# A change to a kernel

A Trainium2 kernel in Tile. Each change is traced through the code before it is run; then its result is given, and at the end why.

## The inputs

From the reference program:

~~~python
kernel_name = 'mk_macaron_d1_jaxref_r8_0da64a'
_drawn_inputs = setup_inputs
def setup_inputs(seed: int=0):
    np.random.seed(seed)
    _w = jnp.asarray
    def _L0_attn_setup():
        import jax, jax.numpy as jnp
        import numpy as np
        BATCH, SEQ, D_EMBED, N_HEADS, D_HEAD = (1, 256, 128, 16, 64)
        MASK_VAL = 10000000000.0
        key = jax.random.key(seed)
        ks = jax.random.split(key, 5)
        s = 1.0 / np.sqrt(D_EMBED).astype(np.float32)
        return {'x': jax.random.normal(ks[0], (BATCH, SEQ, D_EMBED), jnp.float32), 'W_Q': jax.random.normal(ks[1], (N_HEADS, D_HEAD, D_EMBED), jnp.float32) * s, 'W_K': jax.random.normal(ks[2], (N_HEADS, D_HEAD, D_EMBED), jnp.float32) * s, 'W_V': jax.random.normal(ks[3], (N_HEADS, D_HEAD, D_EMBED), jnp.float32) * s, 'W_O': jax.random.normal(ks[4], (N_HEADS, D_EMBED, D_HEAD), jnp.float32) * s}
    _L0_attn_in = _L0_attn_setup()
    def _L0_ffn_setup():
        import jax, jax.numpy as jnp
        import numpy as np
        NEG_INF = jnp.float32(-1000000000.0)
        def _router(x, Wr, br, top_k=2):
            logits = jnp.einsum('bsd,de->bse', x, Wr) + br
            _, top_idx = jax.lax.top_k(logits, top_k)
            num_experts = logits.shape[-1]
            mask = jnp.any(top_idx[..., None] == jnp.arange(num_experts), axis=-2)
            sparse_logits = jnp.where(mask, logits, NEG_INF)
            weights = jax.nn.softmax(sparse_logits, axis=-1)
            return (weights, top_idx, mask)
        key = jax.random.key(seed)
        ks = jax.random.split(key, 8)
        B, S, D, E, H = (4, 256, 128, 8, 512)
        sd = 1.0 / np.sqrt(D)
        sh = 1.0 / np.sqrt(H)
        x = jax.random.normal(ks[0], (B, S, D), dtype=jnp.float32)
        Wr = jax.random.normal(ks[1], (D, E), dtype=jnp.float32) * sd
        br = jnp.zeros((E,), dtype=jnp.float32)
        W1 = jax.random.normal(ks[2], (E, D, H), dtype=jnp.float32) * sd
        b1 = jnp.zeros((E, H), dtype=jnp.float32)
        W2 = jax.random.normal(ks[3], (E, H, D), dtype=jnp.float32) * sh
        b2 = jnp.zeros((E, D), dtype=jnp.float32)
        return {'x': x, 'Wr': Wr, 'br': br, 'W1': W1, 'b1': b1, 'W2': W2, 'b2': b2}
    _L0_ffn_in = _L0_ffn_setup()
    _d = {'L0_attn_x': _L0_attn_in['x'], 'L0_attn_W_Q': _L0_attn_in['W_Q'], 'L0_attn_W_K': _L0_attn_in['W_K'], 'L0_attn_W_V': _L0_attn_in['W_V'], 'L0_attn_W_O': _L0_attn_in['W_O'], 'L0_ffn_Wr': _L0_ffn_in['Wr'], 'L0_ffn_br': _L0_ffn_in['br'], 'L0_ffn_W1': _L0_ffn_in['W1'], 'L0_ffn_b1': _L0_ffn_in['b1'], 'L0_ffn_W2': _L0_ffn_in['W2'], 'L0_ffn_b2': _L0_ffn_in['b2']}
    _x0 = _d['L0_attn_x']
    _d['L0_attn_x'] = jax.random.normal(jax.random.fold_in(jax.random.key(seed), 1), (8, 512, 128), dtype=_x0.dtype)
    del _x0
    return _d
def setup_inputs(seed=0):
    import zlib
    import numpy as np
    out = dict(_drawn_inputs(seed))
    spreads = {'L0_ffn_br': (0.0, 0.1), 'L0_ffn_b1': (0.0, 0.1), 'L0_ffn_b2': (0.0, 0.1)}
    factors = {}
    for name, (base, spread) in spreads.items():
        noise = np.random.default_rng([zlib.crc32(name.encode()), seed]).standard_normal(out[name].shape)
        drawn = base * np.exp(spread * noise) if base else spread * noise
        out[name] = jnp.asarray(drawn.astype(out[name].dtype))
    for name, factor in factors.items():
        out[name] = (out[name] * factor).astype(out[name].dtype)
    return out
~~~

## The kernel

This version passes the check below. Parts that the changes do not touch are left out, as marked.

~~~python
from contextlib import ExitStack, contextmanager, nullcontext
import concourse.bass as bass
import concourse.tile as tile
from concourse import bass_isa, mybir
from concourse._compat import with_exitstack
F32 = mybir.dt.float32
F16 = mybir.dt.float16
BF = mybir.dt.bfloat16
I32 = mybir.dt.int32
AF = mybir.ActivationFunctionType
ALU = mybir.AluOpType
AX = mybir.AxisListType
PSUM = bass.MemoryType.PSUM
DRAM = bass.MemoryType.DRAM
NB, SEQ, D = 8, 512, 128
NH, DH = 16, 64
NE, HID = 8, 512
TS = SEQ // 128
WCOLS = 4 * HID
# ... lines 20 to 23 left out
FIRST, LAST = 0, NB - 1
# ... lines 25 to 28 left out
def drain(steps):
    for _ in steps:
        pass
class Kernel:
    def __init__(self, ctx, tc, a):
        self.ctx, self.tc, self.nc, self.a = ctx, tc, tc.nc, a
        self.groups = 0
# ... lines 36 to 47 stand in the diff
        nc.gpsimd.memset(maskf, 0.0)
        nc.gpsimd.affine_select(
            out=maskf, in_=maskf, pattern=[[-1, 128]], compare_op=ALU.is_ge,
            fill=-(2.0 ** 100), base=0, channel_multiplier=1,
        )
        self.mask = c.tile([128, 512], BF, name="mask")
# ... lines 54 to 61 left out
        self.lowb = c.tile([128, 128], BF, name="lowb")
        nc.vector.tensor_copy(self.lowb, low)
        self.onesb = c.tile([128, 128], BF, name="onesb")
        nc.vector.memset(self.onesb, 1.0)
        self.center = c.tile([128, 128], F32, name="center")
# ... lines 67 to 71 left out
        self.onesp = c.tile([1, 128], F32, name="onesp")
# ... lines 73 to 86 left out
        self.jf = c.tile([24, 64], F32, name="jf")
        nc.vector.tensor_copy(self.jf, ji)
        pi = c.tile([24, 1], I32, name="pi")
        nc.gpsimd.iota(pi, pattern=[[0, 1]], base=0, channel_multiplier=1)
        self.later = c.tile([24, 2], F32, name="later")
        for k in range(2):
            nc.vector.tensor_scalar(
                self.later[:, k : k + 1], pi, float(NE * (k + 1)), -1.0, ALU.is_ge, ALU.mult
            )
# ... lines 96 to 101 stand in the diff
        nc.vector.tensor_scalar(
            self.pick, self.jf[:, 0:NE], self.pf, 1.0 / D, ALU.is_equal, ALU.mult
        )
    def warm_up(self):
        ps = self.mtile([128, 2 * D], "ps_0")
        for _ in range(20):
            self.nc.tensor.matmul(ps, lhsT=self.zero[:, 0:D], rhs=self.zero, start=True, stop=True)
    def pools(self):
        self.small = self.pool("small", 4)
        self.mid = self.pool("mid", 2)
        self.xp = self.pool("x", 5)
        self.rowp = self.pool("rows", 7)
        self.pm = self.pool("pm", 2, space=PSUM)
        self.psS = self.pool("psS", 2, space=PSUM)
        self.psH = self.pool("psH", 1, space=PSUM)
        self.psZ = self.pool("psZ", 2, space=PSUM)
        self.pyf = self.pool("pyf", 1, space=PSUM)
        self.routep = self.pool("routep", 1)
        self.top = self.pool("top", 1)
        self.bx = self.pool("bx", 2)
# ... lines 122 to 128 stand in the diff
        self.A = self.c.tile([128, 2, NH, D], F16, name="A")
        self.wv = self.c.tile([128, 2, NH * DH], F16, name="wvs")
        self.wo = self.c.tile([128, 2, 8, D], F16, name="wos")
        self.room = {
            k: self.dram.tile([max(8 * len(p) + NE - 1 for p in v) * 128, 2 * D], F16, name="xs" + k)
            for k, v in ROOM.items()
        }
    def mtile(self, shape, name):
        return self.pm.tile(shape, F32, name=name, tag="m")
    def rtile(self, shape, name):
        if self.wide:
            return self.mtile(shape, name)
        return self.psH.tile(shape, F32, name=name, tag="h")
    def all_max(self, cols, name):
        ar = self.c.tile([128, cols.shape[1]], F32, name=name + "ar")
        self.nc.gpsimd.partition_all_reduce(ar, cols, 128, bass_isa.ReduceOp.max)
        return ar
    def powers(self, m, p, r):
        nc = self.nc
        nc.vector.tensor_scalar(m, m, 2.0 ** -100, None, ALU.max)
        nc.vector.tensor_scalar(
            p.bitcast(I32), m.bitcast(I32), 0x7F800000, None, ALU.bitwise_and
        )
        nc.vector.reciprocal(r, p)
    def split(self, hi, lo, w, scale):
        nc = self.nc
        nc.scalar.activation(hi, w, AF.Copy, scale=scale)
        nc.vector.scalar_tensor_tensor(lo, w, scale, hi, ALU.mult, ALU.subtract)
    def load_x(self, b, again=False):
        t = self.xp.tile([128, TS, D], F32, name="x")
        src = self.x2d[b] if again else self.a["x"][b].rearrange("(t p) d -> p t d", p=128)
        self.nc.sync.dma_start(out=t, in_=src)
        self.x[b] = t
    def load_weights(self, st):
        nc, a = self.nc, self.a
        w = {}
        w["wr"] = st.tile([128, NE], F32, name="wr")
        w["br"] = st.tile([1, NE], F32, name="br")
        w["b1"] = st.tile([3 * NE, HID], F32, name="b1")
        w["b2"] = st.tile([3 * NE, D], F32, name="b2")
        nc.sync.dma_start(out=w["wr"], in_=a["Wr"])
        nc.sync.dma_start(out=w["br"], in_=a["br"])
        nc.sync.dma_start(out=w["b1"], in_=a["b1"].unsqueeze(0).to_broadcast([3, NE, HID]))
# ... lines 172 to 186 stand in the diff
        w["wq"] = st.tile([DH, NH, D], F32, name="wq")
        w["wk"] = st.tile([DH, NH, D], F32, name="wk")
        nc.sync.dma_start(out=w["wq"], in_=a["WQ"].rearrange("a h e -> h a e"))
        nc.sync.dma_start(out=w["wk"], in_=a["WK"].rearrange("a h e -> h a e"))
    def load_last_weights(self, st, w):
        nc, a = self.nc, self.a
        w["wv"] = st.tile([128, NH * DH], F32, name="wv", tag="w10")
        w["wo"] = st.tile([128, 8, D], F32, name="wo", tag="w11")
        nc.sync.dma_start(out=w["wv"], in_=a["WV"])
        nc.sync.dma_start(out=w["wo"], in_=a["WO"].rearrange("(g p) e -> p g e", p=128))
    def maximum(self, out, src):
        self.nc.vector.tensor_reduce(out, src, AX.X, ALU.max, apply_absolute_value=True)
    def third(self, k, parts, w):
        nc = self.nc
        nc.scalar.copy(parts, w)
        if k < 2:
            nc.vector.scalar_tensor_tensor(
                w, parts, self.later[:, k : k + 1], w, ALU.mult, ALU.add
# ... lines 205 to 314 stand in the diff
                h = 4 * g + j
                nc.tensor.matmul(
# ... lines 317 to 327 stand in the diff
        r = c.tile([128, 3], F32, name="r_a")
        self.powers(ar[:, 0:3], p, r)
        self.rho = c.tile([128, 1], F32, name="rho")
# ... lines 331 to 338 left out
        nc.vector.tensor_scalar(self.u_a, p[:, 2:3], 2.0 ** -8, rr, ALU.mult, ALU.mult)
        nc.vector.tensor_scalar(self.u_a, self.u_a, rr, None, ALU.mult)
        self.u_o = c.tile([128, 1], F32, name="u_o")
# ... lines 342 to 352 stand in the diff
        with self.tc.high_priority(offset=1500) if self.urgent else nullcontext():
            st = self.small.tile([128, n, 6], F32, name=f"bst{n}", bufs=3 if n == TS else 1)
            mv = self.small.tile([128, n, 2], F32, name=f"bmv{n}", bufs=3 if n == TS else 1)
            for i, b in enumerate(seqs):
                for t in range(TS):
                    nc.vector.bn_stats(st[:, TS * i + t, :], self.x[b][:, t, :])
            for t in range(n):
                nc.vector.bn_aggr(mv[:, t, :], st[:, t, :])
            v, r, t2 = (
                self.small.tile([128, n], F32, name=f"{k}{n}", bufs=3 if n == TS else 1)
                for k in ("lnv", "lnr", "lnt")
            )
            g = nc.vector if self.early else g
            g.tensor_scalar(v, mv[:, :, 1], EPS, None, ALU.add)
            g.tensor_scalar(
                r.bitcast(I32), v.bitcast(I32), -0.5, float(0x5F3759DF), ALU.mult, ALU.add
            )
            for _ in range(3):
                g.tensor_tensor(t2, r, r, ALU.mult)
                g.tensor_tensor(t2, t2, v, ALU.mult)
                g.tensor_scalar(t2, t2, -0.5, 1.5, ALU.mult, ALU.add)
                g.tensor_tensor(r, r, t2, ALU.mult)
            if shift:
                g.tensor_tensor(t2, v, r, ALU.mult)
                g.tensor_tensor(mv[:, :, 0], mv[:, :, 0], t2, ALU.subtract)
                g.tensor_scalar(r, r, 4.0, None, ALU.mult)
            else:
                g.tensor_tensor(r, r, self.rho.to_broadcast([128, n]), ALU.mult)
        return {
            b: (mv[:, TS * i : TS * i + TS, 0:1], r[:, TS * i : TS * i + TS])
            for i, b in enumerate(seqs)
        }
    def norm(self, b, st):
        nc, x, g = self.nc, self.x[b], self.nc.gpsimd
        mean, r = st[b]
        with self.tc.high_priority(offset=1500) if self.urgent else nullcontext():
            xn = self.mid.tile([128, TS, D], F32, name="xn")
# ... lines 390 to 400 left out
    def enter(self, piece, i, b, st=None):
        nc = self.nc
        xn = self.norm(b, st or self.stats([b], shift=True))
        rows = self.rowp.tile([128, TS, 2, D], F16, name="rows")
        piece["rows"].append(rows)
        nc.scalar.copy(rows[:, :, 0, :], xn)
        e = nc.vector if self.early else nc.gpsimd
        e.tensor_tensor(rows[:, :, 1, :], xn, rows[:, :, 0, :], ALU.subtract)
        xt = self.mid.tile([128, TS, 2, D], F16, name="xrt", bufs=3)
        self.last_enter = nc.sync.dma_start_transpose(
            xt.rearrange("p t l d -> p (t l) d"), rows.rearrange("p t l d -> p (t l d)")
        ).ins
        piece["xrt", i] = xt
    def logits(self, piece, i, b):
        nc, xt = self.nc, piece["xrt", i]
        ps = self.rtile([128, TS, NE], "ps_r")
        for t in range(TS):
            for k, (wl, xl) in enumerate(((0, 0), (1, 0), (0, 1))):
                nc.tensor.matmul(
                    ps[:, t, :], lhsT=xt[:, t, xl, :], rhs=self.wr[:, wl, :],
                    start=(k == 0), stop=(k == 2),
                )
        nc.vector.tensor_scalar(
            piece["logits"][:, TS * i : TS * i + TS, :], ps, self.u_r, None, ALU.mult
        )
    def open_piece(self, seqs, name):
        T = TS * len(seqs)
        nblk = 2 * T + NE - 1
        lp = self.routep
        piece = {
            "seqs": seqs, "T": T, "nblk": nblk, "rows": [], "name": name,
            "logits": lp.tile([128, T, NE], F32, name="lg" + name),
# ... lines 433 to 435 left out
            "sel": lp.tile([3 * NE, nblk], BF, name="sel" + name),
# ... lines 437 to 441 left out
    def clear(self, k, first, last):
        r = self.room[k][first * 128 : last * 128, :].rearrange("(p r) c -> p r c", p=128)
        self.nc.sync.dma_start(
            out=r, in_=self.zero.unsqueeze(1).to_broadcast([128, last - first, 2 * D])
        )
    def behind(self, ins):
        return nullcontext() if ins is None else self.tc.issue_after(ins)
    def top_two(self, L, T):
        nc, tp = self.nc, self.top
        shape = [128, T, NE]
        r8 = self.r8.unsqueeze(1).to_broadcast(shape)
        m = [tp.tile([128, T], F32, name=f"tm{k}") for k in range(2)]
        oh = [tp.tile(shape, F32, name=f"oh{k}") for k in range(2)]
        v = tp.tile(shape, F32, name="tv")
        iv = tp.tile([128, T], F32, name="ti")
        src = L
        for k in range(2):
            nc.vector.tensor_reduce(m[k], src, AX.X, ALU.max)
            nc.vector.tensor_tensor(v, src, m[k].unsqueeze(2).to_broadcast(shape), ALU.is_equal)
            nc.vector.tensor_tensor(v, v, r8, ALU.mult)
            nc.vector.tensor_reduce(iv, v, AX.X, ALU.max)
            nc.vector.tensor_tensor(oh[k], r8, iv.unsqueeze(2).to_broadcast(shape), ALU.is_equal)
            if k == 0:
# ... lines 465 to 471 stand in the diff
        ex = tp.tile([128, 3, T], F32, name="ex")
        nc.vector.tensor_tensor(ex[:, 0, :], m[0], mm, ALU.subtract)
        nc.vector.tensor_tensor(ex[:, 1, :], m[1], mm, ALU.subtract)
        nc.vector.tensor_scalar(ex[:, 2, :], mm, -1.0, NEG, ALU.mult, ALU.add)
        nc.scalar.activation(ex, ex, AF.Exp)
        den = tp.tile([128, T], F32, name="tden")
# ... lines 478 to 498 stand in the diff
            pool, tag = ((self.psS, "s"), (self.psZ, "z"))[n // 2 % 2]
            hps = pool.tile([128, 512], F32, name="hps", tag=tag)
            for k, (wl, xl) in enumerate(PAIRS):
                nc.tensor.matmul(
                    hps, lhsT=w[:, wl * 512 + q * 128 : wl * 512 + q * 128 + 128],
# ... lines 504 to 513 stand in the diff
        for n in range(count):
            if n + 2 < count:
                h[n + 2] = first(n + 2)
            e, q = divmod(n, 4)
            w = weights(e)
            if q == 0:
# ... lines 520 to 526 stand in the diff
            for t in range(TS):
                for k, (wl, hl) in enumerate(PAIRS):
                    c = 1024 + wl * 512 + q * 128
                    nc.tensor.matmul(
                        y[:, t, :], lhsT=h[n][:, hl, t * 128 : t * 128 + 128],
                        rhs=w[:, c : c + 128], start=False, stop=(q == 3 and k == 2 and t == TS - 1),
# ... lines 533 to 552 stand in the diff
                    i, before.name,
                    mybir.DependencyInfo(
                        mybir.DependencyClass.NoSync, mybir.DependencyReason.DATA
                    ),
                    reason="in_order",
                )
            self.queued[i.engine] = i
    def dispatch(self, piece):
        nc, tc = self.nc, self.tc
        T, nblk, L = piece["T"], piece["nblk"], piece["logits"]
        tp = self.top
        shape = [128, T, NE]
        m, oh, r8 = self.top_two(L, T)
        M = tp.tile([128, T + 1, NE], BF, name="tM")
        nc.vector.tensor_tensor(M[:, 0:T, :], oh[0], oh[1], ALU.add)
        nc.vector.memset(M[:, T, :], 0.0)
        yield
        ps = self.rtile([128, T + 1, NE], "ps_k")
        nc.tensor.matmul(ps, lhsT=self.lowb, rhs=M, start=True, stop=False)
# ... lines 572 to 581 left out
        wide = nb.unsqueeze(1).to_broadcast([128, NE, NE])
# ... lines 583 to 585 left out
        v = tp.tile(shape, F32, name="tv")
        R = tp.tile(shape, F32, name="tl2")
        nc.vector.tensor_tensor(R, ps[:, 0:T, :], base.unsqueeze(1).to_broadcast(shape), ALU.add)
        pf = tp.tile([128, T, 2], F32, name="pf")
        for k in range(2):
            nc.vector.tensor_tensor(v, oh[k], R, ALU.mult)
            nc.vector.tensor_reduce(pf[:, :, k], v, AX.X, ALU.add)
        nc.vector.tensor_copy(piece["pos"], pf)
        ti = tp.tile([128, NE, NE], F32, name="ttri2")
        nc.vector.tensor_tensor(ti, self.tri, wide, ALU.mult)
        incl = tp.tile([128, NE], F32, name="incl")
        nc.vector.tensor_reduce(incl, ti, AX.X, ALU.add)
        K = 3 * NE
        ge = tp.tile([K, nblk, NE], BF, name="ge")
        nc.vector.tensor_tensor(
            ge, self.jf[:, 0:nblk].unsqueeze(2).to_broadcast([K, nblk, NE]),
            incl[0:K, :].unsqueeze(1).to_broadcast([K, nblk, NE]), ALU.is_ge,
        )
        ef = tp.tile([K, nblk], F32, name="ef")
# ... lines 605 to 612 stand in the diff
        yield from self.dispatch(piece)
        yield
        group = f"scatter{self.groups}"
        self.groups += 1
        for t in range(T):
            for k in range(2):
                ins = nc.gpsimd.indirect_dma_start(
# ... lines 620 to 624 left out
                ins = ins.ins
                tc.declare_no_dep(ins, group=group, reason="the rows written are distinct")
                tc.add_to_no_dep_group(group, ins)
            yield
    def fetch(self, piece, j):
# ... lines 630 to 646 left out
        wt = self.bw.tile([128, WCOLS], F16, name="wt")
        ins = nc.sync.dma_start(
# ... lines 649 to 656 left out
        wt, xt, c = piece["wt", j], piece["xt", j // 4], j % 4 * 128
        hps = (self.psS if self.wide else self.psH).tile(
            [128, 4, 128], F32, name="hps", tag="s" if self.wide else "h"
        )
# ... lines 661 to 674 left out
    def blocks(self, piece):
        nc = self.nc
        nblk = piece["nblk"]
        drain(piece["send"])
# ... lines 679 to 711 left out
    def combine(self, piece, i, b, t):
        nc, x = self.nc, self.x[b]
        drain(piece["work"])
# ... lines 715 to 749 left out
        self.tp = self.pool("tp", 3)
    def attn_in(self, b):
        nc = self.nc
        xn = self.norm(b, self.stats([b], shift=False))
        rows = self.mid.tile([128, 2, TS, D], F16, name="arow")
        nc.scalar.copy(rows[:, 0], xn)
        e = nc.vector if self.early else nc.gpsimd
        last = e.tensor_tensor(rows[:, 1], xn, rows[:, 0], ALU.subtract)
        xt = self.ap.tile([128, 2, SEQ], F16, name="axt")
        nc.sync.dma_start_transpose(
            xt.rearrange("p l (t d) -> p (l t) d", d=128), rows.rearrange("p l t d -> p (l t d)")
        )
        return {"b": b, "xt": xt, "last": last.ins}
# ... lines 763 to 770 left out
        ps = self.mtile([128, 512], "ps_v")
# ... lines 772 to 777 left out
        ps = ps.rearrange("p (h d) -> p h d", d=DH)
# ... lines 779 to 782 left out
        ps = self.mtile([128, 512], "ps_y")
# ... lines 784 to 799 left out
        ps = self.psS.tile([128, 512], F32, name="ps_s", tag="s")
# ... lines 801 to 870 left out
    def attn_out(self, s, i):
        nc, b = self.nc, s["b"]
        ps = self.mtile([128, D], "ps_o")
        n = 0
        for half in range(2):
            for c in range(4):
                for wl, zl in PAIRS:
                    nc.tensor.matmul(
                        ps, lhsT=s["zT", half][:, i, zl * 4 + c, :],
# ... lines 880 to 884 left out
        nc.vector.scalar_tensor_tensor(
            x[:, i, :], ps, self.u_o, x[:, i, :], ALU.mult, ALU.add
# ... lines 887 to 889 left out
    def run(self):
        nc = self.nc
        self.early = True
        self.wide = True
# ... lines 894 to 896 left out
        p1 = [self.open_piece(s, f"a{i}") for i, s in enumerate(FFN1)]
        p2 = [self.open_piece(s, f"b{i}") for i, s in enumerate(FFN2)]
        where1 = {b: (p, i) for p in p1 for i, b in enumerate(p["seqs"])}
        where2 = {b: (p, i) for p in p2 for i, b in enumerate(p["seqs"])}
        where2[LAST] = None
# ... lines 902 to 942 stand in the diff
        for h in range(2):
            self.project(seqs[0], h)
        self.early = False
        self.wide = False
        N = NB * 8
        events, paced = [], []
        def at(t, f, *args):
            events.append((t, f, args))
        def pace(gen, units, t0, t1):
            paced.append([gen, units, t0, t1, 0])
        def tick(t):
            events.sort(key=lambda e: e[0])
            while events and events[0][0] <= t:
                _, f, args = events.pop(0)
# ... lines 957 to 971 left out
        def enter(p, i, b):
            with self.behind(self.pool_gate):
                self.enter(p, i, b)
# ... lines 975 to 1037 left out
        for i, b in enumerate(p2[2]["seqs"]):
            drain(self.finish(p2[2], i, b))
        for t in range(TS):
            self.attn_out(seqs[LAST], t)
        self.early = True
        ends["rows"].clear()
        self.enter(ends, 0, LAST)
        self.logits(ends, 0, LAST)
        wts = {}
        def fetched(e):
            if e not in wts:
                wts[e] = self.bw.tile([128, WCOLS], F16, name="wt")
                with self.behind(self.wdma[-1]):
                    nc.sync.dma_start(out=wts[e], in_=self.wd[e])
            return wts[e]
# ... lines 1053 to 1059 stand in the diff
        nc.sync.dma_start(
            out=self.a["out"][LAST].rearrange("(t p) d -> p t d", p=128), in_=self.x[LAST]
        )
@with_exitstack
def macaron(ctx: ExitStack, tc: tile.TileContext, a):
    Kernel(ctx, tc, a).run()
def kernel(**inputs):
    import numpy as np
    import concourse.bacc as bacc
    from concourse.bass_utils import run_bass_kernel_spmd
    i = {k: np.asarray(v) for k, v in inputs.items()}
    host = {
# ... lines 1072 to 1074 left out
        "WV": i["L0_attn_W_V"].reshape(NH * DH, D).T,
# ... lines 1076 to 1095 left out
~~~

## The check

Each version is built for the chip and then run in the instruction-level simulator with its race detector on. The run must end, and the outputs must be finite and agree with the reference within bounds. A version can fail by a data race, a semaphore race, a deadlock, NaN or inf, wrong values, a read of memory that it has not written, or a refusal by the build. The simulator fills memory that was never written with NaN and refuses most reads of bytes that still belong to an earlier tile. Tile gives a tile its slot at its first write; tiles of one tag take their slots in the order in which the code first writes them, while other ready work may be reordered; a deadlock over slots is found when the kernel is built.

## Change 1, to the kernel above

~~~diff
--- before.py
+++ after.py
@@ -36,12 +36,16 @@
         self.wdma = []
         self.pool_gate = None
         self.queued = {}
+        self.pulse = []
     def pool(self, name, bufs, **kw):
         return self.ctx.enter_context(self.tc.tile_pool(name=name, bufs=bufs, **kw))
     def constants(self):
         nc = self.nc
         c = self.pool("const", 1)
         self.c = c
+        self.lift = c.tile([128, 2], F32, name="lift")
+        nc.vector.memset(self.lift[:, 0:1], 2.0 ** 3)
+        nc.vector.memset(self.lift[:, 1:2], 2.0 ** 12)
         self.zero = c.tile([128, 2 * D], F16, name="zero")
         nc.vector.memset(self.zero, 0.0)
         maskf = c.tile([128, 128], F32, name="maskf")
@@ -96,6 +100,14 @@
         nc.vector.tensor_scalar(pi, pi, NE - 1, None, ALU.bitwise_and)
         self.pf = c.tile([24, 1], F32, name="pf")
         nc.vector.tensor_copy(self.pf, pi)
+        nc.vector.tensor_scalar(pi, pi, NE - 2, None, ALU.bitwise_and)
+        pe = c.tile([24, 1], F32, name="pe")
+        nc.vector.tensor_copy(pe, pi)
+        self.pair = c.tile([24, NE // 2], F32, name="pair")
+        nc.vector.tensor_scalar(
+            self.pair, self.jf[:, 0:NE].rearrange("p (g k) -> p g k", k=2)[:, :, 0], pe, None,
+            ALU.is_equal,
+        )
         self.one_hot = c.tile([3 * NE, NE], BF, name="one_hot")
         nc.vector.tensor_scalar(self.one_hot, self.jf[:, 0:NE], self.pf, None, ALU.is_equal)
         self.pick = c.tile([3 * NE, NE], BF, name="pick")
@@ -122,7 +134,7 @@
         self.bw = self.pool("bw", 5)
         self.bh = self.pool("bh", 4)
         self.by = self.pool("by", 2)
-        self.gp = self.pool("gp", 4)
+        self.gp = self.pool("gp", 3)
         self.dram = self.pool("dram", 1, space=DRAM)
         self.x = {}
         self.x2d = self.dram.tile([NB, 128, TS, D], F32, name="x2d")
@@ -172,15 +184,13 @@
         nc.sync.dma_start(out=w["b2"], in_=a["b2"].unsqueeze(0).to_broadcast([3, NE, D]))
         w["w1"] = [st.tile([128, 2, HID], F32, name=f"w1{g}", tag=f"w1{g}") for g in range(4)]
         w["w2"] = [st.tile([128, 2, 4, D], F32, name=f"w2{g}") for g in range(4)]
-        for g in range(4):
-            e = slice(2 * g, 2 * g + 2)
-            nc.sync.dma_start(out=w["w1"][g], in_=a["W1"][e].rearrange("e d h -> d e h"))
-        self.load_w2(w, 0)
+        self.load_pair(w, 0)
         return w
-    def load_w2(self, w, g):
-        self.nc.sync.dma_start(
-            out=w["w2"][g],
-            in_=self.a["W2"][2 * g : 2 * g + 2].rearrange("e (q p) d -> p e q d", p=128),
+    def load_pair(self, w, g):
+        nc, a, e = self.nc, self.a, slice(2 * g, 2 * g + 2)
+        nc.sync.dma_start(out=w["w1"][g], in_=a["W1"][e].rearrange("e d h -> d e h"))
+        nc.sync.dma_start(
+            out=w["w2"][g], in_=a["W2"][e].rearrange("e (q p) d -> p e q d", p=128)
         )
     def load_more_weights(self, st, w):
         nc, a = self.nc, self.a
@@ -205,110 +215,101 @@
             )
     def bound(self, out, junk, w):
         return self.nc.scalar.activation(junk, w, AF.Abs, accum_out=out).ins
-    def scale(self, cols, name, lift, p, s):
-        nc = self.nc
-        ar = self.all_max(cols, name)
-        m = self.c.tile([128, 1], F32, name=name + "m")
-        nc.vector.tensor_reduce(m, ar, AX.X, ALU.max)
-        self.powers(m, p, s)
-        nc.vector.tensor_scalar(s, s, lift, None, ALU.mult)
-    def weights(self, st, w, ends):
+    def first_steps(self, st, w, ends):
         nc, c = self.nc, self.c
         self.wd = self.dram.tile([NE, 128, WCOLS], F16, name="wd")
-        wst = [st.tile([128, 2, WCOLS], F16, name=f"wst{g}") for g in range(4)]
-        mx = st.tile([128, 9], F32, name="mx")
-        mxr = st.tile([128, 1], F32, name="mxr")
-        s = c.tile([128, 3], F32, name="s_f")
-        p = c.tile([128, 3], F32, name="p_f")
-        b1 = st.tile([3 * NE, HID], BF, name="b1s")
+        w["st"] = [st.tile([128, 2, WCOLS], F16, name=f"wst{g}") for g in range(4)]
+        w["b1s"] = st.tile([3 * NE, HID], BF, name="b1s")
+        w["b1m"] = st.tile([128, 1], F32, name="b1m")
+        w["hot"] = [c.tile([3 * NE, 2], BF, name=f"hot{g}") for g in range(4)]
         self.b2 = c.tile([3 * NE, D], BF, name="b2s")
-        b2 = st.tile([3 * NE, D], BF, name="b2p")
-        self.wr = c.tile([128, 2, NE], F16, name="wrs")
-        self.u_r = c.tile([128, 1], F32, name="u_r")
-        nc.vector.memset(mx[:, 4:5], 0.0)
-        self.maximum(mx[0:NE, 4:5], w["b1"][0:NE])
-        self.third(0, b1, w["b1"])
+        self.u_y = c.tile([128, 4], F32, name="u_y")
+        s_y = c.tile([128, 4], F32, name="s_y")
+        w["sy"] = s_y
+        nc.vector.memset(w["b1m"], 0.0)
+        self.maximum(w["b1m"][0:NE, :], w["b1"][0:NE])
+        self.third(0, w["b1s"], w["b1"])
         self.enter(ends, 0, FIRST)
         for g in range(1, 4):
-            self.load_w2(w, g)
-        nc.vector.tensor_scalar(mx[0:NE, 4:5], mx[0:NE, 4:5], 1.0 / D, None, ALU.mult)
-        ps_r = self.mtile([128, NE], "ps_wr")
-        nc.tensor.matmul(ps_r, lhsT=self.center, rhs=w["wr"], start=True, stop=False)
-        nc.tensor.matmul(ps_r, lhsT=self.onesp, rhs=w["br"], start=False, stop=True)
-        self.third(1, b1, w["b1"])
-        self.third(2, b1, w["b1"])
-        def w1_bound(g):
-            self.maximum(mx[:, g : g + 1], w["w1"][g].rearrange("p e h -> p (e h)"))
-        def w2_bound(g):
-            self.bound(
-                mx[:, 5 + g : 6 + g], wst[g][:, 0, 1024:2048],
-                w["w2"][g].rearrange("p e q d -> p (e q d)"),
-            )
-        where = [(self.psS, "s"), (self.psS, "s"), (self.psZ, "z"), (self.psZ, "z"),
-                 (self.psH, "h"), (self.pyf, "y"), (self.pm, "m"), (self.psZ, "z")]
+            self.load_pair(w, g)
+        self.third(1, w["b1s"], w["b1"])
+        ps = self.mtile([128, NE], "ps_wr")
+        nc.tensor.matmul(ps, lhsT=self.center, rhs=w["wr"], start=True, stop=False)
+        nc.tensor.matmul(ps, lhsT=self.onesp, rhs=w["br"], start=False, stop=True)
+        mx = st.tile([128, 2], F32, name="mxr")
+        self.maximum(mx[:, 0:1], ps)
+        nc.vector.tensor_scalar(mx[:, 1:2], w["b1m"], 1.0 / D, None, ALU.mult)
+        self.third(2, w["b1s"], w["b1"])
+        m = self.all_max(mx, "r")
+        w["b1m"] = m[:, 1:2]
+        p = c.tile([128, 1], F32, name="p_r")
+        s = c.tile([128, 1], F32, name="s_r")
+        self.powers(m[:, 0:1], p, s)
+        nc.vector.tensor_scalar(s, s, 2.0 ** 5, None, ALU.mult)
+        self.u_r = c.tile([128, 1], F32, name="u_r")
+        nc.vector.tensor_scalar(self.u_r, p, 2.0 ** -7, None, ALU.mult)
+        self.wr = c.tile([128, 2, NE], F16, name="wrs")
+        self.split(self.wr[:, 0, :], self.wr[:, 1, :], ps, s)
+    def pair_weights(self, st, w, g):
+        nc, c, wst = self.nc, self.c, w["st"][g]
+        mx = st.tile([128, 2], F32, name="mx", bufs=2)
+        self.maximum(mx[:, 0:1], w["w1"][g].rearrange("p e h -> p (e h)"))
+        self.bound(mx[:, 1:2], wst[:, 0, 1024:2048], w["w2"][g].rearrange("p e q d -> p (e q d)"))
+        yield
         w1c = []
-        def center(e):
-            pool, tag = where[e]
-            ps = pool.tile([128, HID], F32, name="ps_w1", tag=tag)
+        for k in range(2):
+            ps = self.mtile([128, HID], "ps_w1")
             nc.tensor.matmul(
-                ps, lhsT=self.center, rhs=w["w1"][e // 2][:, e % 2, :], start=True, stop=False
+                ps, lhsT=self.center, rhs=w["w1"][g][:, k, :], start=True, stop=False
             )
             nc.tensor.matmul(
-                ps, lhsT=self.pick[:, e : e + 1].to_broadcast([3 * NE, 128]), rhs=b1,
-                start=False, stop=True,
+                ps, lhsT=self.pick[:, 2 * g + k : 2 * g + k + 1].to_broadcast([3 * NE, 128]),
+                rhs=w["b1s"], start=False, stop=True,
             )
             w1c.append(ps)
-        def w1_split(e):
-            we = wst[e // 2][:, e % 2]
-            self.split(we[:, 0:512], we[:, 512:1024], w1c[e], s[:, 0:1])
-        def w2_split(e):
-            we = wst[e // 2][:, e % 2]
+        m = self.all_max(mx, f"f{g}")
+        nc.vector.tensor_tensor(m[:, 0:1], m[:, 0:1], w["b1m"], ALU.max)
+        p = c.tile([128, 2], F32, name=f"p_f{g}")
+        s = c.tile([128, 2], F32, name=f"s_f{g}")
+        self.powers(m, p, s)
+        nc.vector.tensor_tensor(s, s, self.lift, ALU.mult)
+        yield
+        for k in range(2):
+            self.split(wst[:, k, 0:512], wst[:, k, 512:1024], w1c[k], s[:, 0:1])
+            if k == 0:
+                s_y = w["sy"][:, g : g + 1]
+                nc.vector.tensor_scalar(s_y, s[:, 0:1], 4.0, s[:, 1:2], ALU.mult, ALU.mult)
+                nc.vector.tensor_scalar(
+                    w["hot"][g], self.one_hot[:, 2 * g : 2 * g + 2], s_y[0 : 3 * NE, :], None,
+                    ALU.mult,
+                )
+                nc.vector.tensor_scalar(
+                    self.u_y[:, g : g + 1], p[:, 0:1], 2.0 ** -18, p[:, 1:2], ALU.mult, ALU.mult
+                )
+            yield
+        for k in range(2):
             self.split(
-                we[:, 1024:1536], we[:, 1536:2048],
-                w["w2"][e // 2][:, e % 2].rearrange("p q d -> p (q d)"), s[:, 1:2],
-            )
-            if e % 2 == 1:
-                g = e // 2
+                wst[:, k, 1024:1536], wst[:, k, 1536:2048],
+                w["w2"][g][:, k].rearrange("p q d -> p (q d)"), s[:, 1:2],
+            )
+            if k == 1:
                 self.last_wd = nc.sync.dma_start(
-                    out=self.wd[2 * g : 2 * g + 2].rearrange("e p c -> p e c"), in_=wst[g]
+                    out=self.wd[2 * g : 2 * g + 2].rearrange("e p c -> p e c"), in_=wst
                 ).ins
-        w1_bound(0)
-        self.maximum(mxr, ps_r)
-        self.scale(mxr, "r", 2.0 ** 5, p[:, 2:3], s[:, 2:3])
-        self.split(self.wr[:, 0, :], self.wr[:, 1, :], ps_r, s[:, 2:3])
-        nc.vector.tensor_scalar(self.u_r, p[:, 2:3], 2.0 ** -7, None, ALU.mult)
-        for e in range(7):
-            center(e)
-            if e % 2 == 1:
-                w1_bound(e // 2 + 1)
-        for k in range(3):
-            self.third(k, b2, w["b2"])
-        self.scale(mx[:, 0:5], "f0", 2.0 ** 3, p[:, 0:1], s[:, 0:1])
-        w2_bound(0)
-        w2_bound(1)
-        self.logits(ends, 0, FIRST)
-        for e in range(3):
-            w1_split(e)
-        center(7)
-        w2_bound(2)
-        w1_split(3)
-        w2_bound(3)
-        self.scale(mx[:, 5:9], "f1", 2.0 ** 12, p[:, 1:2], s[:, 1:2])
-        for e in range(4, 8):
-            w1_split(e)
-        self.u_y = c.tile([128, 1], F32, name="u_y")
-        nc.vector.tensor_scalar(
-            self.u_y, p[:, 0:1], 2.0 ** -18, p[:, 1:2], ALU.mult, ALU.mult
-        )
-        s_y = c.tile([128, 1], F32, name="s_y")
-        nc.vector.tensor_scalar(s_y, s[:, 0:1], 4.0, s[:, 1:2], ALU.mult, ALU.mult)
-        nc.vector.tensor_scalar(self.b2, b2, s_y[0 : 3 * NE, :], None, ALU.mult)
-        w2_split(0)
-        return [wst[e // 2][:, e % 2] for e in range(NE)], w2_split
+            yield
+    def pairs_done(self, w):
+        nc, K = self.nc, 3 * NE
+        v = self.c.tile([K, 4], F32, name="syv")
+        nc.vector.tensor_tensor(v, self.pair, w["sy"][0:K, :], ALU.mult)
+        self.s_y = self.c.tile([K, 1], F32, name="sye")
+        nc.vector.tensor_reduce(self.s_y, v, AX.X, ALU.add)
+        self.hot = self.c.tile([K, NE], BF, name="hot")
+        nc.vector.tensor_scalar(self.hot, self.one_hot, self.s_y, None, ALU.mult)
     def attn_weights(self, st, w):
         nc, c = self.nc, self.c
         A = [st.tile([128, 8, D], F32, name="A32", tag=f"w1{2 + g}") for g in range(2)]
         mx = st.tile([128, 6], F32, name="mx2")
+        self.load_last_weights(st, w)
         for g in range(4):
             ps = self.mtile([128, 4, D], "ps_a")
             for j in range(4):
@@ -317,11 +318,15 @@
                     ps[:, j, :], lhsT=w["wk"][:, h, :], rhs=w["wq"][:, h, :], start=True, stop=True
                 )
             nc.scalar.copy(A[g // 2][:, g % 2 * 4 : g % 2 * 4 + 4, :], ps)
+            yield
         for g in range(4):
             Ag = A[g // 2][:, g % 2 * 4 : g % 2 * 4 + 4]
             self.maximum(mx[:, 2 + g : 3 + g], Ag.rearrange("p h d -> p (h d)"))
+            if g % 2 == 1:
+                yield
         self.maximum(mx[:, 0:1], w["wv"])
-        self.maximum(mx[:, 1:2], w["wo"].rearrange("p g e -> p (g e)"))
+        self.bound(mx[:, 1:2], self.wo[:, 0], w["wo"].rearrange("p g e -> p (g e)"))
+        yield
         ar = self.all_max(mx, "a")
         nc.vector.tensor_reduce(ar[:, 2:3], ar[:, 2:6], AX.X, ALU.max)
         p = c.tile([128, 3], F32, name="p_a")
@@ -342,11 +347,17 @@
         nc.vector.tensor_scalar(
             self.u_o, p[:, 0:1], 2.0 ** -19, p[:, 1:2], ALU.mult, ALU.mult
         )
-        self.split(self.wv[:, 0], self.wv[:, 1], w["wv"], s[:, 0:1])
+        yield
         for g in range(2):
             h = slice(8 * g, 8 * g + 8)
             self.split(self.A[:, 0, h], self.A[:, 1, h], A[g], s[:, 2:3])
-        self.split(self.wo[:, 0], self.wo[:, 1], w["wo"], s[:, 1:2])
+            yield
+        self.split(self.wv[:, 0], self.wv[:, 1], w["wv"], s[:, 0:1])
+        yield
+        nc.scalar.activation(self.wo[:, 0], w["wo"], AF.Copy, scale=s[:, 1:2])
+        nc.gpsimd.tensor_scalar(w["wo"], w["wo"], s[:, 1:2], None, ALU.mult)
+        nc.gpsimd.tensor_tensor(self.wo[:, 1], w["wo"], self.wo[:, 0], ALU.subtract)
+        yield
     def stats(self, seqs, shift):
         nc, g = self.nc, self.nc.gpsimd
         n = TS * len(seqs)
@@ -465,7 +476,7 @@
                 src = tp.tile(shape, F32, name="tl2")
                 nc.vector.scalar_tensor_tensor(src, oh[0], -3e38, L, ALU.mult, ALU.add)
         return m, oh, r8
-    def shares(self, m, T, out):
+    def shares(self, m, oh, T, out):
         nc, tp = self.nc, self.top
         mm = tp.tile([128, T], F32, name="mm")
         nc.vector.tensor_scalar(mm, m[0], NEG, None, ALU.max)
@@ -478,21 +489,31 @@
         nc.vector.tensor_tensor(den, ex[:, 0, :], ex[:, 1, :], ALU.add)
         nc.vector.scalar_tensor_tensor(den, ex[:, 2, :], NE - 2.0, den, ALU.mult, ALU.add)
         nc.vector.reciprocal(den, den)
-        nc.vector.tensor_scalar(den, den, self.u_y, None, ALU.mult)
         for k in range(2):
-            nc.vector.tensor_tensor(out[:, :, k], ex[:, k, :], den, ALU.mult)
-    def dense(self, b, piece, weights):
+            nc.vector.tensor_tensor(ex[:, k, :], ex[:, k, :], den, ALU.mult)
+        if out is None:
+            return ex
+        v = tp.tile([128, T, NE], F32, name="tv")
+        u = tp.tile([128, T], F32, name="ti")
+        for k in range(2):
+            nc.vector.tensor_tensor(
+                v.rearrange("p t (g k) -> p t g k", k=2),
+                oh[k].rearrange("p t (g k) -> p t g k", k=2),
+                self.u_y.unsqueeze(1).unsqueeze(3).to_broadcast([128, T, 4, 2]), ALU.mult,
+            )
+            nc.vector.tensor_reduce(u, v, AX.X, ALU.add)
+            nc.vector.tensor_tensor(out[:, :, k], ex[:, k, :], u, ALU.mult)
+    def dense(self, b, piece, weights, hot):
         nc, x = self.nc, self.x[b]
         xt = piece["xrt", 0]
         m, oh, _ = self.top_two(piece["logits"], TS)
-        w2 = self.top.tile([128, TS, 2], F32, name="w2")
-        self.shares(m, TS, w2)
+        ex = self.shares(m, oh, TS, None)
         shape = [128, TS, NE]
-        wt = self.top.tile(shape, F32, name="wts")
+        share = self.top.tile(shape, F32, name="share")
         for k in range(2):
-            wide = w2[:, :, k : k + 1].to_broadcast(shape)
+            wide = ex[:, k, :].unsqueeze(2).to_broadcast(shape)
             nc.vector.tensor_tensor(oh[k], oh[k], wide, ALU.mult)
-        nc.vector.tensor_tensor(wt, oh[0], oh[1], ALU.add)
+        nc.vector.tensor_tensor(share, oh[0], oh[1], ALU.add)
         def first(n):
             e, q = divmod(n, 4)
             w = weights(e)
@@ -504,10 +525,11 @@
                     rhs=xt[:, :, xl, :], start=(k == 0), stop=(k == 2),
                 )
             h = self.bh.tile([128, 2, 512], F16, name="h")
-            nc.scalar.activation(h[:, 0, :], hps, AF.Relu)
-            nc.vector.scalar_tensor_tensor(
+            a = nc.scalar.activation(h[:, 0, :], hps, AF.Relu)
+            d = nc.vector.scalar_tensor_tensor(
                 h[:, 1, :], hps, 0.0, h[:, 0, :], ALU.max, ALU.subtract
             )
+            self.pulse.append((a.ins, d.ins))
             return h
         count = 4 * NE
         h = {n: first(n) for n in range(2)}
@@ -520,7 +542,7 @@
                 pool, tag = ((self.pyf, "y"), (self.psH, "h"))[e % 2]
                 y = pool.tile([128, TS, D], F32, name="yps", tag=tag)
                 nc.tensor.matmul(
-                    y, lhsT=self.one_hot[:, e : e + 1].to_broadcast([3 * NE, 128]),
+                    y, lhsT=hot(e).to_broadcast([3 * NE, 128]),
                     rhs=self.b2.unsqueeze(1).to_broadcast([3 * NE, TS, D]),
                     start=True, stop=False,
                 )
@@ -533,20 +555,35 @@
                     )
             del h[n]
             if q == 3:
-                for t in range(TS):
-                    nc.vector.scalar_tensor_tensor(
-                        x[:, t, :], y[:, t, :], wt[:, t, e : e + 1], x[:, t, :],
-                        ALU.mult, ALU.add,
+                if e % 2 == 0:
+                    wt = self.top.tile([128, TS, 2], F32, name="wt", bufs=2)
+                    nc.vector.tensor_scalar(
+                        wt, share[:, :, e : e + 2], self.u_y[:, e // 2 : e // 2 + 1], None, ALU.mult
                     )
+                if e == NE - 1 or self.early:
+                    for t in range(TS):
+                        nc.vector.scalar_tensor_tensor(
+                            x[:, t, :], y[:, t, :], wt[:, t, e % 2 : e % 2 + 1], x[:, t, :],
+                            ALU.mult, ALU.add,
+                        )
+                else:
+                    yw = self.mid.tile([128, TS, D], F32, name="xn")
+                    for t in range(TS):
+                        nc.scalar.activation(
+                            yw[:, t, :], y[:, t, :], AF.Copy, scale=wt[:, t, e % 2 : e % 2 + 1]
+                        )
+                    nc.gpsimd.tensor_tensor(x, x, yw, ALU.add)
             yield
     @contextmanager
-    def in_order(self):
+    def in_order(self, *engines):
         traced = self.nc.cur_bb.bb.instructions
         last = traced[-1]
         yield
         assert traced is self.nc.cur_bb.bb.instructions
         start = next(k for k in reversed(range(len(traced))) if traced[k] is last) + 1
         for i in traced[start:]:
+            if i.engine not in engines:
+                continue
             before = self.queued.get(i.engine)
             if before is not None:
                 self.tc.add_manual_dep(
@@ -605,8 +642,10 @@
         nc.vector.tensor_reduce(ef, ge, AX.X, ALU.add)
         nc.vector.tensor_scalar(ef, ef, NE - 1.0, None, ALU.min)
         nc.vector.tensor_copy(piece["eid"], ef[0:1, :])
-        nc.vector.tensor_scalar(piece["sel"], ef, self.pf, None, ALU.is_equal)
-        self.shares(m, T, piece["w"])
+        nc.vector.tensor_scalar(
+            piece["sel"], ef, self.pf, self.s_y, ALU.is_equal, ALU.mult
+        )
+        self.shares(m, oh, T, piece["w"])
     def scatter(self, piece):
         nc, tc, T = self.nc, self.tc, piece["T"]
         assert len(piece["rows"]) == len(piece["seqs"])
@@ -902,41 +941,88 @@
         logits = self.routep.tile([128, TS, NE], F32, name="lg")
         ends = {"rows": [], "logits": logits}
         with self.tc.tile_pool(name="stage", bufs=1) as st:
-            with self.in_order():
+            PE, ACT, DVE, POOL, SP = (
+                e.engine for e in (nc.tensor, nc.scalar, nc.vector, nc.gpsimd, nc.sync)
+            )
+            with self.in_order(PE, ACT, DVE, SP):
                 self.warm_up()
                 self.load_x(FIRST)
                 w = self.load_weights(st)
-                first, w2_split = self.weights(st, w, ends)
+                self.first_steps(st, w, ends)
                 self.load_more_weights(st, w)
                 for b in (1, 2, 3, 4):
                     self.load_x(b)
-                e = 1
-                for n, _ in enumerate(self.dense(FIRST, ends, lambda e: first[e])):
-                    if n % 2 == 0 and e < NE:
-                        w2_split(e)
-                        e += 1
-            with self.behind(self.last_wd):
-                self.load_last_weights(st, w)
-            self.attn_weights(st, w)
+                pairs = [self.pair_weights(st, w, g) for g in range(4)]
+                next(pairs[0])
+                next(pairs[0])
+                for k in range(3):
+                    self.third(k, self.b2, w["b2"])
+                next(pairs[0])
+                self.logits(ends, 0, FIRST)
+                for _ in range(2):
+                    next(pairs[0])
+                next(pairs[1])
+                next(pairs[1])
+            self.early = False
+            with self.tc.high_priority(offset=3000):
+                attn = self.attn_weights(st, w)
+                def route():
+                    p = p1[0]
+                    m = self.stats(p["seqs"], shift=True)
+                    yield
+                    yield
+                    yield
+                    for i, b in enumerate(p["seqs"]):
+                        self.enter(p, i, b, m)
+                        yield
+                    yield
+                    yield
+                    for i, b in enumerate(p["seqs"]):
+                        self.logits(p, i, b)
+                    yield
+                    yield from p["send"]
+                routing = route()
+                plan = {}
+                def at(step, *when):
+                    for n in when:
+                        plan.setdefault(n, []).append(step)
+                at(pairs[0], 0)
+                at(pairs[1], 1, 2, 3, 4)
+                at(pairs[2], 3, 5, 8, 9, 10, 11)
+                at(pairs[3], 12, 14, 17, 18, 19, 20)
+                at(routing, 2, 3, 4, 6, 8, 12, 13, 16, 24, 26, *range(27, 32))
+                at(attn, 14, 15, 16, 17, 21, 22, 23, 25, 28, 29, 30)
+                def weights(e):
+                    return w["st"][e // 2][:, e % 2]
+                def hot(e):
+                    return w["hot"][e // 2][:, e % 2 : e % 2 + 1]
+                for n, _ in enumerate(self.dense(FIRST, ends, weights, hot)):
+                    a, d = self.pulse[max(0, n - 1)]
+                    with self.behind(a), self.behind(d):
+                        for g in plan.get(n, []):
+                            next(g, None)
+                    if n == 23:
+                        self.pairs_done(w)
+                        self.clear("a", 0, 31)
+                drain(attn)
+                drain(routing)
+            self.clear("b", 0, 47)
+            p = p1[1]
             self.urgent = False
-            self.early = False
-            for p, k in ((p1[0], "a"), (p1[1], "b")):
-                m = self.stats(p["seqs"][0:2], shift=True)
-                for i, b in enumerate(p["seqs"]):
-                    if i == 2:
-                        for later in p["seqs"][2:]:
-                            self.load_x(later)
-                        m.update(self.stats(p["seqs"][2:], shift=True))
-                    self.enter(p, i, b, m)
-                    self.logits(p, i, b)
-                with self.behind(self.last_enter):
-                    self.clear(k, 0, {"a": 31, "b": 47}[k])
-                drain(p["send"])
+            m = self.stats(p["seqs"][0:2], shift=True)
+            for i, b in enumerate(p["seqs"]):
+                if i == 2:
+                    for later in p["seqs"][2:]:
+                        self.load_x(later)
+                    m.update(self.stats(p["seqs"][2:], shift=True))
+                self.enter(p, i, b, m)
+                self.logits(p, i, b)
+            drain(p["send"])
             self.urgent = True
         self.attn_pools()
-        seqs = {}
         self.early = True
-        seqs[0] = self.attn_in(0)
+        with self.in_order(PE, ACT, DVE):
+            seqs = {0: self.attn_in(0)}
         self.pool_gate = None
         for t in range(TS):
             self.values(seqs[0], 0, t)
@@ -1053,7 +1139,7 @@
         for e in range(4):
             fetched(e)
         n = 0
-        for _ in self.dense(LAST, ends, fetched):
+        for _ in self.dense(LAST, ends, fetched, lambda e: self.hot[:, e : e + 1]):
             n += 1
             if n % 4 == 0:
                 fetched(min(n // 4 + 3, NE - 1))
~~~

### Trace

1. The hunks, in order.
- `pulse` list; const tiles `lift` [128,2] and `pair` [24,4]; `gp` goes from 4 to 3 buffers.
- `load_pair` loads W1 and W2 pair by pair.
- `weights` becomes `first_steps`, the generator `pair_weights`, and `pairs_done`. `u_y` becomes [128,4]; `hot` is new; `b2` stays unscaled; W1 products use tag "m" (2 banks).
- `attn_weights` becomes a generator; the wo bound uses `bound`; its low part moves to GpSimd.
- `shares` takes `oh`; `dense` takes `hot`, and, except where `e == NE - 1 or self.early`, adds y through ACT and GpSimd using tag "xn".
- `in_order` filters by engine; `sel` gains a factor `s_y`; `run` interleaves everything by `plan`.

2. Constants. After the AND with 7, `pf` is copied; the AND with 6 then gives 0,0,2,2,4,4,6,6 per group of eight. `pair` compares columns 0,2,4,6 with it, so row p has its one at column (p mod 8)//2. `pf` was copied before `pi` was overwritten, and Tile orders that WAR.

3. Scales. Formerly s0 = 2^3/p0, s1 = 2^12/p1, s_y = 4·s0·s1, u_y = 2^-18·p0·p1. `lift` holds 2^3 and 2^12, so each pair has the same formula. The bias term was one_hot × (b2·s_y); now it is (one_hot·s_y) × b2. s_y is a power of two, so bf16 holds it exactly. `pairs_done` sums one nonzero product per row, also exact. In `dispatch`, `sel` is (ef == pf)·s_y[p], where row p belongs to expert p mod 8: the same product. `shares` picks `u_y[e//2]` through the one-hot and multiplies by it; `dense` uses `self.u_y[:, e // 2 : e // 2 + 1]` for both experts of a pair. The bias bound b1/D still enters through `ALU.max`. The router keeps 2^5 and 2^-7.

4. Are the weights written before they are read in the trace? `pair_weights` has six steps: bounds, products, W1 k=0 (with s_y, hot, u_y), W1 k=1, W2 k=0, W2 k=1 with the DMA. Pair 0 takes five before `dense` and the sixth at n=0. Expert 1's W1 is first read by `first(4)` in trip 2, its W2 in trip 4. Pair 1 takes two early and then 1,2,3,4; `first(8)` is traced in trip 6, W2 of expert 2 in trip 8. Pair 2 takes 3,5,8,9,10,11; `first(16)` is in trip 14, W2 in trip 16. Pair 3 takes 12,14,17,18,19,20; `first(24)` is in trip 22, `first(28)` in 26, W2 of expert 7 in 28. `hot(e)` is read at 4e, and the last pair's is written at 17. All precede their reads.

5. Is `self.s_y` set before `dispatch`? Routing steps are stats at 2, two empty ones at 3 and 4, then an `enter` each at 6 and 8. `clear("b", 0, 47)` fits a five-sequence piece, and the old second-piece loop needed its first two sequences already loaded from 1..4, which points to two sequences in p1[0]. Logits come at 16 and `send` starts at 24. `pairs_done` runs at the end of trip 23, with all four s_y columns written by 17. Even a third `enter` would only shift later steps back. `clear("a")` is also traced at 23, before the scatters.

6. Tag "m" has two slots. Early on: ps_0, ps_wr, then pair 0's two products. `logits` takes a third tile with `self.wide` true, but `next(pairs[0])` has already traced the split that frees the first product. Pair 1's two products come after the second split and the logits read. Every slot that the forced in-order section needs is freed by earlier instructions.

7. At n=14 pair 3 writes two "m" products whose splits are traced only at 17 and 18, yet `attn` writes `ps_a` at 14, 15, 16, and routing writes two `ps_r` at 16. Does this deadlock? The first `ps_a` must wait for the split of trip 17. That split needs `s` (from trip 14), the product, and `pulse[16]`. `first(16)` is traced in trip 14 ahead of the plan, uses "s" or "z" banks, and needs pair 2's weights only. Nothing in that chain reads `ps_a` or the A tiles. `in_order` has closed and `behind` ties only ACT and DVE work to dense instructions, so the split can be scheduled while `ps_a` waits. Afterwards each `ps_a` and `ps_r` has its reader traced directly behind it. The wait is finite: a delay rather than a cycle.

8. Other tags. "xrt" has three slots: `ends` keeps one until `first(31)`, and two routed sequences keep two until 16, exactly three. "xn" has two: `yw` at 3,7,11,... and `norm` at 6 and 8 each finish within their own step. `h` has at most three live of four. `mx` has two; pair 2's starts at n=3 after pair 0's reduction. A[0], A[1] use tags w12, w13, whose old tiles are last read at 5 and 14; wv, wo use w10, w11, free earlier. "tv", "ti", "oh0", "oh1": dense finishes with them before its loop, and `shares` takes its "tv" after dispatch's last use. "wt" has two slots for one pair at a time.

9. Operand legality. `yw` is ACT reading PSUM y with a [128,1] scale; GpSimd adds SBUF to SBUF. The new wo operations on GpSimd are SBUF only. The `u_y` broadcast has three free dims [T,4,2]; the Trainium skill describes the tensor-tensor layout as three 3-D patterns, and the partition count is a separate field, so it fits.

10. `self.bound(mx[:, 1:2], self.wo[:, 0], ...)`: the output is [128,8,128], the input [128,1024]. Both have 1024 elements per partition in the same order, and the output is junk. Would the builder demand equal shapes? The Trainium skill does not say. The printed lines show no such refusal, so a small risk stays. The number changes from a maximum to a sum of absolutes, near 70 instead of 0.5. Since `u_o` uses the same `p[:, 1:2]`, the scale cancels if the left-out lines form `s` from `r`. The scaled wo gets smaller, so it cannot overflow; the high/low fp16 pair loses only bits far below the check.

11. wo's last writes: ACT reads w["wo"], GpSimd overwrites it, then subtracts the high part. Tile orders the WAR, and `drain(attn)` stands inside the stage pool. The drop in `gp` to 3 touches `combine`, whose lines are left out; space otherwise grows only by small tiles.

12. Weighing. Weight and scale order holds at every trip. The riskiest access is the first `ps_a` at n=14 with both "m" slots taken, closed by the split at n=17 being tied only to `pulse[16]`. What remains is the shape pair in `bound` and the unseen `gp` user. The forecast is a pass.

Verdict before the run: it passes the check (chance of passing: 69 in 100).

### Result

The version passed the check.

## Why change 1 passed

A near version deadlocked:

~~~text
DeadlockException: Deadlock detected!
Tile x_1582 (needed by I-1583, InstDMACopy from kernel.py::171) is waiting for a slot of tag 'x' (without tag= or offset=, a tile's tag is its name) of pool 'x' (bufs=5); all of that tag's slots are held by x_1578, x_1580, x_245, x_359, x_361.
Tile ps_a_912 (needed by I-913, InstMatmult from kernel.py::316) is waiting for a slot of tag 'm' of pool 'pm' (bufs=2); all of that tag's slots are held by ps_w1_890, ps_w1_893.
If the tiles on a line above must be live at the same time, raise bufs= for their tag or give some of them another tag.
  line 1172, in kernel: with tile.TileContext(nc, schedule_with_timeline_sim=True) as tc:
~~~

From that version to this one:

~~~diff
--- before.py
+++ after.py
@@ -37,4 +37,5 @@
         self.pool_gate = None
         self.queued = {}
+        self.pulse = []
     def pool(self, name, bufs, **kw):
         return self.ctx.enter_context(self.tc.tile_pool(name=name, bufs=bufs, **kw))
@@ -525,8 +526,9 @@
                 )
             h = self.bh.tile([128, 2, 512], F16, name="h")
-            nc.scalar.activation(h[:, 0, :], hps, AF.Relu)
-            nc.vector.scalar_tensor_tensor(
+            a = nc.scalar.activation(h[:, 0, :], hps, AF.Relu)
+            d = nc.vector.scalar_tensor_tensor(
                 h[:, 1, :], hps, 0.0, h[:, 0, :], ALU.max, ALU.subtract
             )
+            self.pulse.append((a.ins, d.ins))
             return h
         count = 4 * NE
@@ -963,5 +965,5 @@
                 next(pairs[1])
             self.early = False
-            with self.in_order(PE, ACT, DVE):
+            with self.tc.high_priority(offset=3000):
                 attn = self.attn_weights(st, w)
                 def route():
@@ -985,5 +987,6 @@
                     for n in when:
                         plan.setdefault(n, []).append(step)
-                at(pairs[1], 0, 1, 2, 3)
+                at(pairs[0], 0)
+                at(pairs[1], 1, 2, 3, 4)
                 at(pairs[2], 3, 5, 8, 9, 10, 11)
                 at(pairs[3], 12, 14, 17, 18, 19, 20)
@@ -995,6 +998,8 @@
                     return w["hot"][e // 2][:, e % 2 : e % 2 + 1]
                 for n, _ in enumerate(self.dense(FIRST, ends, weights, hot)):
-                    for g in plan.get(n, []):
-                        next(g, None)
+                    a, d = self.pulse[max(0, n - 1)]
+                    with self.behind(a), self.behind(d):
+                        for g in plan.get(n, []):
+                            next(g, None)
                     if n == 23:
                         self.pairs_done(w)
~~~

The most fragile place is the pool tag "m", which has two slots. At n=14, `next` on `pairs[3]` fills both with `ps_w1`. `attn_weights` then asks for `ps_a` in the same trip, while the splits that free the slots are traced only at 17 and 18.

In the near version `with self.in_order(PE, ACT, DVE):` covered this section. The ACT copy of `ps_a` is traced at 14, so the ACT part of the split at 17 had to come after it. The copy needs its matmul, the matmul needs a slot, and the slot needs that split: a cycle. The message names it: `ps_a_912` waits for tag 'm', held by `ps_w1_890` and `ps_w1_893`. The waiting `x_1582` is likely downstream of it.

The passing version replaces the chain by `high_priority(offset=3000)` and `with self.behind(a), self.behind(d):`. The split at 17 is tied to `pulse[16]`, the Relu and subtraction of `first(16)`, and neither reads `ps_a`. The split may therefore be scheduled before the waiting copy.

The deciding rule comes from the code and the message: an engine-order edge must not put the release of a slot behind a user waiting for it. The near version's deadlock is found while building, so no program reaches a chip. A chip run of the passing version is not run.

The trace in hindsight. The forecast was right. Step 7 decided it: it found both "m" slots full at n=14 and traced the release at 17 through `pulse[16]`.

One clause of step 7 is false: "needs pair 2's weights only". `first(16)` also reads `xt` and takes an `h` slot. With four slots it reuses that of `h[12]`, whose last matmuls read expert 3's W2, from pair 1. Those are written by n=4, so the conclusion stands.

The trip counts in steps 4 and 5 recount correctly.

Step 10 rested on left-out lines for how `s` follows from `r`, and on a guess about shapes in `bound`; step 11 left the user of `gp` unseen. The pass settles these doubts for the build and the simulator.

To carry over. When weight preparation is interleaved into a loop under per-engine program-order edges, check for each shared PSUM tag that the instruction releasing a slot is not forced behind a reader of the next tile waiting for that slot.
